# A change to a kernel

A Trainium2 kernel in raw Bass. Each change is traced through the code before it is run; then its result is given, and at the end why.

## The inputs

From the reference program:

~~~python
kernel_name = 'mk_hybrid_d1_jaxref_r8_fc5d6f'
~~~

The reference program's inputs, by name, type and shape:

~~~text
L0_attn_a_x: float32 [1, 2048, 128]
L0_attn_a_adaptive_scale: float32 [16]
L0_attn_a_Wq: float32 [1024, 128]
L0_attn_a_bq: float32 [1024]
L0_attn_a_Wk: float32 [1024, 128]
L0_attn_a_bk: float32 [1024]
L0_attn_a_Wv: float32 [1024, 128]
L0_attn_a_bv: float32 [1024]
L0_attn_a_Wo: float32 [128, 1024]
L0_attn_a_bo: float32 [128]
L0_attn_a_gamma: float32 [128]
L0_attn_a_beta: float32 [128]
L0_attn_b_w_aq: float32 [128, 8, 128]
L0_attn_b_w_ak: float32 [128, 8, 128]
L0_attn_b_w_av: float32 [128, 8, 128]
L0_attn_b_w_ao: float32 [8, 128, 128]
L0_ffn_W1: float32 [128, 512]
L0_ffn_b1: float32 [512]
L0_ffn_W2: float32 [512, 128]
L0_ffn_b2: float32 [128]
~~~

## The kernel

This version passes the check below. Parts that the changes do not touch are left out, as marked.

~~~python
from contextlib import ExitStack
import numpy as np
import concourse.bass as bass
from concourse import mybir
F32 = mybir.dt.float32
F32R = mybir.dt.float32r
F16 = mybir.dt.float16
I32 = mybir.dt.int32
ALU = mybir.AluOpType
ACT = mybir.ActivationFunctionType
X_AXIS = mybir.AxisListType.X
P = 128
T = 2048
D = 128
TILES = T // P
BLK = 512
BLOCKS = T // BLK
BT = BLK // P
EPS = 1e-5
HA, DA = 16, 64
SCALE_A = DA ** -0.5
ITER_A = HA // 2
UNITS_A = 2 * BLOCKS
STEPS_A = TILES // 2
G_A = UNITS_A * STEPS_A
SLOTS_A = 4
# ... lines 27 to 30 left out
WV_AT = 2 * DA + 1
BV_AT = WV_AT + DA
WCOL = BV_AT + DA
V1_AT = 2
V2_AT = V1_AT + DA
VCOL = V2_AT + DA
HB, DB = 8, 128
VB = DB + 1
ITER_B = HB // 2
UNITS_B = 2 * BLOCKS
MASKED = -1e30
INTER = 512
CH = INTER // P
# ... lines 44 to 49 stand in the diff
G_B = 2 * sum(steps_b(q) for q in range(BLOCKS))
def ring_items_a(ul, step, first, last):
    hs, qb = divmod(ul, BLOCKS)
    ahead, at = (1, 2 * step + 4) if step < 6 else (2, 2 * step - 12)
    items = []
    if step == 6 and not (last and ul + 1 == UNITS_A):
        items += [("rows", 1)]
    if not (last and ul + ahead >= UNITS_A):
        items += [("max", ahead, at), ("max", ahead, at + 1)]
# ... lines 59 to 71 left out
    hs, qb = divmod(ul, BLOCKS)
# ... lines 73 to 92 left out
    hs, qb = divmod(ul, BLOCKS)
# ... lines 94 to 101 left out
ROWS_LEAD = BLOCKS + 2 + 16
# ... lines 103 to 118 left out
def build(nc, x, adaptive_scale, Wq, bq, Wk, bk, Wv, bv, Wo, bo, gamma, beta,
          w_aq, w_ak, w_av, w_ao, W1, b1, W2, b2, rope_cos, rope_sin, out):
    ctx = ExitStack()
    with ctx:
        def sb(name, shape, dt=F32):
            return ctx.enter_context(nc.sbuf_tensor(name, shape, dt))
        def pb(name, shape):
            return ctx.enter_context(nc.psum_tensor(name, shape, F32))
        def sem(name):
            return ctx.enter_context(nc.semaphore(name))
        X = sb("X", [P, TILES, D])
        XN = sb("XN", [P, TILES, D])
        XNT = sb("XNT", [P, T])
        VP = sb("VP", [P, 2, TILES, VCOL], F16)
        PAB = sb("PAB", [P, 2 * TILES * VB])
        RAW = sb("RAW", [P, 4 * HA * DA])
# ... lines 135 to 143 stand in the diff
        W1s = sb("W1s", [P, INTER])
        W2s = sb("W2s", [P, CH, D])
        ident = sb("ident", [P, P])
        rowmask = sb("rowmask", [AUX, BT, P])
        bo_b = sb("bo_b", [P, D])
# ... lines 149 to 158 left out
        negmax = sb("negmax", [P, BT])
        negparts = sb("negparts", [P, AUX])
        rden = sb("rden", [P, BT])
        ones_f = sb("ones_f", [P, P])
        vsum = sb("vsum", [P, 1])
        vbound = sb("vbound", [P, 1])
# ... lines 165 to 170 stand in the diff
        QL = [sb(f"QL{i}", [P, T], F32R) for i in range(2)]
        ident_r = sb("ident_r", [P, P], F32R)
        later_keys = sb("later_keys", [P, P], F32R)
        later_keys_t = sb("later_keys_t", [P, P], F32R)
        ones_r = sb("ones_r", [AUX, P], F32R)
        MROW = sb("MROW", [AUX, 2, BLK], F32R)
        wqk_raw = RAW[:, 0:HA * P].rearrange("p (h c) -> p h c", c=P)
        wv_raw = RAW[:, HA * P:HA * P + HA * DA].rearrange("p (j c) -> p j c", c=P)
        wo_raw = RAW[:, HA * P + HA * DA:HA * P + 2 * HA * DA].rearrange("p (j c) -> p j c", c=P)
        braw = F[0:HA, 1, 0:P]
        sraw = F[:, 1, P:P + HA]
        WQK = SHARED[:, 0:HA * WCOL].rearrange("p (h c) -> p h c", c=WCOL)
        WoT = SHARED[:, HA * WCOL:HA * WCOL + 8 * D].rearrange("p (j c) -> p j c", c=D)
        A2 = SHARED[:, HA * WCOL + 8 * D:HA * WCOL + 8 * D + T].rearrange("p (t c) -> p t c", c=D)
        COS = SHARED[:, 0:T]
        SIN = SHARED[:, T:2 * T]
        WAO = SHARED[:, 2 * T:2 * T + HB * D].rearrange("p (h c) -> p h c", c=D)
        WQKB = RAW[:, 0:HB * 2 * DB].rearrange("p (h a c) -> p h a c", a=2, c=DB)
        WVB = RAW[:, HB * 2 * DB:HB * 3 * DB].rearrange("p (h c) -> p h c", c=DB)
        half_ab = SLOTS_A * BLK
        PA = PAB[:, 0:half_ab].bitcast(F16).rearrange("p (s q) -> p s q", s=SLOTS_A)
        PB = PAB[:, half_ab:2 * half_ab].bitcast(F16).rearrange("p (s q) -> p s q", s=SLOTS_A)
        VBS = PAB[:, :].rearrange("p (a t c) -> p a t c", a=2, c=VB)
        PRB = PR[:, 0, :].rearrange("p (s q) -> p s q", s=2)
        MB = VF
        SWAP = PR[:, 1, :].rearrange("p (s q) -> p s q", s=2)
        HID = [VP[:, :, :, :].rearrange("p a t c -> p (a t c)")[:, 0:2 * CH * BLK].bitcast(F32),
               PAB[:, 0:CH * BLK]]
        HID = [h.rearrange("p (j q) -> p j q", j=CH) for h in HID]
        mask_raw = F[:, 0, 0:2 * P].rearrange("p (a c) -> p a c", a=2)
        ST = [pb(f"ST{i}", [P, 2 * BLK]) for i in range(2)]
        RING = [pb(f"RING{i}", [P, BLK]) for i in range(2)]
        OO = pb("OO", [P, 2 * BLK])
        O = [OO[:, 0:BLK], OO[:, BLK:2 * BLK]]
        RING3 = [RING[0], RING[1], O[1]]
        QUARTER = [ST[i // 2][:, (i % 2) * BLK:(i % 2 + 1) * BLK] for i in range(4)]
        SB = [QUARTER[0], QUARTER[1]]
        OB = [(O[0], QUARTER[2]), (O[1], QUARTER[3])]
        x_in = [sem(f"x_in{b}") for b in range(BLOCKS)]
        w_in = sem("w_in")
# ... lines 211 to 214 left out
        const_r = sem("const_r")
        chain = sem("chain")
# ... lines 217 to 219 left out
        rstd_ready = sem("rstd_ready")
        y_applied = sem("y_applied")
        y_ready = sem("y_ready")
        xn_ready = sem("xn_ready")
        xnt_put = sem("xnt_put")
# ... lines 225 to 230 stand in the diff
        wt_act = sem("wt_act")
        wt_dve = sem("wt_dve")
        ones_set = sem("ones_set")
        parts_moved = [sem(f"parts_moved{i}") for i in range(2)]
        p_low_ready = sem("p_low_ready")
# ... lines 236 to 247 left out
        def phase(n):
# ... lines 249 to 255 left out
            s.max_ready = sem(f"max_ready_{n}")
# ... lines 257 to 259 left out
            s.exps = sem(f"exps_{n}")
# ... lines 261 to 263 left out
        sa, sbb = phase("a"), phase("b")
# ... lines 265 to 267 left out
        block = ctx.enter_context(nc.Block())
        @block.sync
        def _(sp):
            xin = x[0].rearrange("(t p) c -> p t c", p=P)
            for b in range(BLOCKS):
                sp.dma_start(X[:, b * BT:(b + 1) * BT, :], xin[:, b * BT:(b + 1) * BT, :]).then_inc(x_in[b], 16)
            sp.dma_start(wqk_raw[0:DA, :, :], Wq.rearrange("(h d) c -> d h c", d=DA)).then_inc(w_in, 16)
            sp.dma_start(wqk_raw[DA:P, :, :], Wk.rearrange("(h d) c -> d h c", d=DA)).then_inc(w_in, 16)
            sp.dma_start(braw[:, 0:DA], bq.rearrange("(h d) -> h d", d=DA)).then_inc(w_in, 16)
            sp.dma_start(braw[:, DA:P], bk.rearrange("(h d) -> h d", d=DA)).then_inc(w_in, 16)
            sp.dma_start(sraw, adaptive_scale.partition_broadcast(P)).then_inc(w_in, 16)
            sp.dma_start(wv_raw, Wv.rearrange("(j p) c -> p j c", p=P)).then_inc(vw_in, 16)
            sp.dma_start(wo_raw, Wo.rearrange("p (j c) -> p j c", c=P)).then_inc(vw_in, 16)
            sp.dma_start(WQK[:, :, BV_AT:WCOL], bv.rearrange("(h d) -> h d", d=DA).partition_broadcast(P)
                         ).then_inc(vw_in, 16)
            for dst, src in ((bo_b, bo), (gamma_b, gamma), (beta_b, beta), (b2_b, b2)):
                sp.dma_start(dst[:, :], src.partition_broadcast(P)).then_inc(c_in, 16)
            sp.dma_start(b1c[:, :], b1.rearrange("(j p) -> p j", p=P), allow_slow_non_contiguous=True
                         ).then_inc(fw_in, 16)
            sp.dma_start(W1s[:, :], W1).then_inc(fw_in, 16)
            sp.dma_start(W2s[:, :, :], W2.rearrange("(j p) n -> p j n", p=P)).then_inc(fw_in, 16)
            wait(sp, wt_put, 8)
            sp.dma_start(WQKB[:, :, 0, :], w_aq).then_inc(bweights, 16)
            sp.dma_start(WQKB[:, :, 1, :], w_ak).then_inc(bweights, 16)
            sp.dma_start(WVB, w_av).then_inc(bweights, 16)
            def move_parts(hs, blk, item, scores_before):
# ... lines 294 to 304 stand in the diff
                head = g // STEPS_A // BLOCKS
                for n, item in ITEMS_A[g]:
                    if item[0] == "project":
                        move_parts((head + 1) % 2, item[1], n, head * BLOCKS * STEPS_A)
            wait(sp, sa.ring_taken, END_A)
            sp.dma_start(COS, rope_cos).then_inc(bweights, 16)
            sp.dma_start(SIN, rope_sin).then_inc(bweights, 16)
            sp.dma_start(WAO, w_ao.rearrange("h d m -> d h m")).then_inc(bweights, 16)
            oout = out[0].rearrange("(t p) c -> p t c", p=P)
            for b in range(BLOCKS):
                wait(sp, x_ready, BLOCKS + b + 1)
                sp.dma_start(oout[:, b * BT:(b + 1) * BT, :], X[:, b * BT:(b + 1) * BT, :]).then_inc(out_done, 16)
            wait(sp, out_done, 16 * BLOCKS)
        @block.gpsimd
        def _(pool):
            tick = [0]
            def link(ins):
                tick[0] += 1
                ins.then_inc(pchain, 1)
                pool.wait_ge(pchain, tick[0])
            link(pool.memset(ident[:, :], 0.0))
            pool.affine_select(out=ident[:, :], in_=ident[:, :], compare_op=ALU.not_equal, fill=1.0, base=0,
                               pattern=[[-1, P]], channel_multiplier=1).then_inc(consts, 1)
            link(pool.memset(mask_raw, 0.0))
# ... lines 329 to 332 left out
            link(pool.memset(rowmask[:, :, :], 0.0))
            for half in range(2):
                ins = pool.affine_select(out=rowmask[:, :, :], in_=rowmask[:, :, :], compare_op=ALU.not_equal,
                                         fill=1.0, base=-half * BT, pattern=[[-1, BT], [0, P]],
                                         channel_multiplier=1)
                if half == 0:
# ... lines 339 to 350 stand in the diff
                vp = VP[:, hs, half * 8:half * 8 + 8, :]
                vf = VF[:, half, :].rearrange("p (t c) -> p t c", c=DA)
                pool.wait_ge(v_high, index + 1)
                pool.tensor_tensor(vp[:, :, V2_AT:VCOL], vf, vp[:, :, V1_AT:V2_AT], ALU.subtract
                                   ).then_inc(v_ready, 1)
            def p_low(step, g):
                pool.wait_ge(sa.exps, g + 1)
                wait(pool, sa.pv, g - SLOTS_A + 1)
                s = step % SLOTS_A
                pool.tensor_tensor(PB[:, s, :], PR[:, step % 2, :], PA[:, s, :], ALU.subtract
                                   ).then_inc(p_low_ready, 1)
            for half in range(2):
                values_rest(0, half, half)
            pool.wait_ge(c_in, 64)
            pool.wait_ge(xnt_put, BLOCKS)
            pool.tensor_tensor(XN[:, :, :], XN[:, :, :], bo_b[:, :].unsqueeze(1).broadcast_to((P, TILES, D)),
                               ALU.add).then_inc(xbo, 1)
            pool.tensor_tensor(X[:, :, :], X[:, :, :], beta_b[:, :].unsqueeze(1).broadcast_to((P, TILES, D)),
                               ALU.add).then_inc(xbo, 1)
            for g in range(ITER_A * G_A):
                u, step = divmod(g, STEPS_A)
                head = u // BLOCKS
                if step == 0 and u % BLOCKS == 0 and head + 1 < HA:
                    pool.tensor_copy(WST[:, (head + 1) % 2, 0:WCOL], WQK[:, head + 1, :]).then_inc(sa.wst_ready, 1)
                for n, item in values_before(g, 2):
                    values_rest((head + 1) % 2, item[1], (head + 1) * 2 + item[1])
                p_low(step, g)
            for b in range(BLOCKS):
                pool.wait_ge(y_applied, b + 1)
                y = XN[:, b * BT:(b + 1) * BT, :]
                pool.tensor_tensor(y, y, gamma_b[:, :].unsqueeze(1).broadcast_to((P, BT, D)), ALU.mult
                                   ).then_inc(y_ready, 1)
            pool.wait_ge(bweights, 16 * 6)
            def stage_b(par, head):
                pool.tensor_copy(WST[:, par, 0:2 * DB], WQKB[:, bass.ds(head, 1), :, :].rearrange(
                    "p z a c -> p (z a c)"))
                pool.tensor_copy(WST[:, par, 2 * DB:3 * DB], WVB[:, bass.ds(head, 1), :].rearrange(
                    "p z c -> p (z c)")).then_inc(sbb.wst_ready, 1)
            stage_b(0, 0)
            def rope_sum_b(j, item):
                pool.wait_ge(sbb.ring_taken, item + 1)
                s = j % 2
                pool.tensor_tensor(F[:, s, :], F[:, s, :], SWAP[:, s, :], ALU.add).then_inc(sbb.rope_summed, 1)
            def low_b(hs, j, index):
                q = slice(j // 2 * BLK, (j // 2 + 1) * BLK)
                high, low = ((QH, QL), (KH, KL))[j % 2]
                pool.wait_ge(sbb.high_ready, index + 1)
                pool.tensor_tensor(low[hs][:, q], F[:, j % 2, :], high[hs][:, q].bitcast(F32),
# ... lines 399 to 406 left out
            def heads_b(it, first=False, last=False):
                k = SKIP if first else 0
                for ul in range(UNITS_B):
                    hs, qb = divmod(ul, BLOCKS)
                    head = it * 2 + hs + 1
                    if qb == 0 and not (last and hs == 1):
                        stage_b(1 - hs, head)
                    for step in range(steps_b(qb)):
                        for item in ring_items_b(ul, step, first, last):
                            if item[0] == "project":
                                rope_sum_b(item[1], LEAD_B - SKIP + it * RING_B + k)
                                low_b(1 - hs, item[1], head * 2 * BLOCKS + item[1])
# ... lines 419 to 424 left out
        def _(act):
            def deviations(n):
                act.wait_ge(var_ready, n + 1)
                slot = n % SLOTS_LN
                act.activation(std[:, slot, :], meanvar[:, slot, :, 1], ACT.Sqrt, bias=eps[:, :]
                               ).then_inc(std_ready, 1)
            def transposed_block(n, bank):
                act.wait_ge(xnt_put, n + 1)
                b = n % BLOCKS
                act.activation(XNT[:, b * BLK:(b + 1) * BLK], bank, ACT.Copy).then_inc(xnt_ready, 1)
# ... lines 435 to 440 stand in the diff
            act.activation(PR[:, 1, :].rearrange("p (h c) -> p h c", c=DA), WQK[:, :, BV_AT:WCOL], ACT.Square,
                           scale=0.125).then_inc(squared, 1)
            for i in range(4, 8):
                act.wait_ge(wt_put, i + 1)
                if i == 4:
                    act.wait_ge(vscale_ready, 2)
                bank = QUARTER[i % 4]
                src4 = bank.rearrange("p (a c) -> p a c", c=P)
                if i < 6:
                    ins = act.activation(WQK[:, (i - 4) * 8:(i - 3) * 8, WV_AT:BV_AT],
                                         bank.rearrange("p (a c) -> p a c", c=DA), ACT.Copy, scale=vup[:, 0:1])
                else:
                    ins = act.activation(WoT[:, (i - 6) * 4:(i - 6) * 4 + 4, :], src4, ACT.Copy,
                                         scale=vdown[:, 0:1])
                ins.then_inc(wt_act, 1)
            for b in range(BLOCKS):
                transposed_block(b, O[b % 2][:, :])
            def values_first(hs, half, item):
                vp = VP[:, hs, half * 8:half * 8 + 8, :]
                vf = VF[:, half, :].rearrange("p (t c) -> p t c", c=DA)
                act.wait_ge(sa.ring_taken, item + 1)
                act.activation(vp[:, :, V1_AT:V2_AT], vf, ACT.Copy).then_inc(v_high, 1)
            for half in range(2):
                values_first(0, half, BLOCKS + half)
            for g in range(ITER_A * G_A):
# ... lines 466 to 474 stand in the diff
                for j in range(CH):
                    n = (r * BLOCKS + b) * CH + j
                    act.wait_ge(hid_put, n + 1)
                    wait(act, ffn_put, r * BLOCKS + b - 1)
                    act.activation(HID[b % 2][:, j, :], QUARTER[j], ACT.Relu, bias=b1c[:, j:j + 1]
# ... lines 480 to 496 left out
            def high_part_b(hs, j, index, scores_before):
# ... lines 498 to 500 left out
                high = (QH, KH)[j % 2]
                act.activation(high[hs][:, q], F[:, j % 2, :], ACT.Copy).then_inc(sbb.high_ready, 1)
# ... lines 503 to 514 left out
            def exps_b(it, first=False, last=False):
# ... lines 516 to 518 left out
                for ul in range(UNITS_B):
# ... lines 520 to 522 left out
                    for step in range(n):
# ... lines 524 to 526 left out
                        act.activation(PRB[:, step % 2, c0:BLK], SB[step % 2][:, c0:BLK], ACT.Exp,
                                       scale=1.0 / DB).then_inc(sbb.exps, 1)
# ... lines 529 to 533 left out
                        if step + 2 < n or spread is not None:
                            act.wait_ge(sbb.exps, g)
                        if step + 2 < n:
                            fill(step % 2, ul % 2, max(0, step + 2 - BT * qb) * P)
                        elif spread is not None:
# ... lines 539 to 560 left out
        def _(dve):
            tick = [0]
            def link(ins):
                ins.then_inc(chain, 1)
                tick[0] += 1
                dve.wait_ge(chain, tick[0])
            def statistics(n, b, src):
                for i in range(BT):
                    ins = dve.bn_stats(stats[:, i, :], src[:, b * BT + i, :])
                link(ins)
# ... lines 571 to 573 left out
            def normalise(n, b, src=X, signal=xn_ready):
# ... lines 575 to 578 left out
                for i in range(BT):
                    ins = dve.tensor_scalar(XN[:, b * BT + i, :], src[:, b * BT + i, :], meanvar[:, slot, i, 0:1],
                                            rstd[:, slot, i:i + 1], ALU.subtract, ALU.mult)
                ins.then_inc(signal, 1)
            dve.memset(eps[:, :], EPS)
            dve.memset(ones_f[:, :], 1.0)
            dve.memset(ones_r[:, :].bitcast(F32), 1.0).then_inc(const_r, 1)
# ... lines 586 to 589 left out
                    dve.wait_ge(x_in[b + 1], 16)
                    dve.wait_ge(var_ready, b + 1)
                    statistics(b + 1, b + 1, X)
                normalise(b, b)
            dve.wait_ge(consts, 3)
# ... lines 595 to 601 stand in the diff
                link(dve.tensor_scalar(vbound[:, :], RING[0][:, 0:1], 1e-30, 1e35, ALU.max, ALU.min))
                link(dve.tensor_scalar(vexp[:, :].bitcast(I32), vbound[:, :].bitcast(I32), 1, 0x7F800000,
                                       ALU.arith_shift_right, ALU.bitwise_and))
                dve.tensor_scalar(vup[:, :].bitcast(I32), vexp[:, :].bitcast(I32), -1.0, float(204 << 23),
                                  ALU.mult, ALU.add).then_inc(vscale_ready, 1)
                dve.tensor_scalar(vdown[:, :].bitcast(I32), vexp[:, :].bitcast(I32), 1.0, float(50 << 23),
# ... lines 608 to 633 stand in the diff
                wait(dve, v_ready, index - 1)
                dve.tensor_tensor(VF[:, half, :].rearrange("p (t c) -> p t c", c=DA),
                                  bank[:, :].rearrange("p (t c) -> p t c", c=DA),
                                  WST[:, hs, BV_AT:WCOL].unsqueeze(1).broadcast_to((P, 8, DA)),
                                  ALU.add).then_inc(sa.ring_taken, 1)
            def take_max(s, bank, item, qt, c, width, chunks, last):
                dve.wait_ge(s.ring_put, item + 1)
                dve.reduce_max(maxes[:, qt, c:c + 1], bank[:, 0:width], X_AXIS).then_inc(s.ring_taken, 1)
                if last:
                    dve.wait_ge(s.ring_taken, item + 1)
                    link(dve.tensor_reduce(negmax[:, :], maxes[:, :, 0:chunks], X_AXIS, ALU.max, negate=True))
# ... lines 645 to 659 stand in the diff
                rows = bank[0:count, 0:P].unsqueeze(1).broadcast_to((count, BT, P))
                dve.tensor_tensor(dst.rearrange("p (a c) -> p a c", c=P), rows, rowmask[0:count, :, :],
                                  ALU.mult).then_inc(s.ring_taken, 1)
            def take_turned(s, bank, item):
                dve.wait_ge(s.ring_put, item + 1)
                dve.tensor_copy(AT[:, :], bank[:, :]).then_inc(s.ring_taken, 1)
            def take_output(s, bank, item, acc, qb):
                dve.wait_ge(s.ring_put, item + 1)
                a = acc[:, qb * BT:(qb + 1) * BT, :]
                dve.tensor_tensor(a, a, bank[:, :].rearrange("p (a c) -> p a c", c=D),
                                  ALU.add).then_inc(s.ring_taken, 1)
            def normalise_a(ul, units_done):
# ... lines 672 to 674 left out
                link(dve.reciprocal(rden[:, :], o[:, :, 0]))
                dve.tensor_tensor(A2[:, qb * BT:(qb + 1) * BT, hs * DA:(hs + 1) * DA], o[:, :, V1_AT:V2_AT],
                                  rden[:, :].unsqueeze(2).broadcast_to((P, BT, DA)), ALU.mult
                                  ).then_inc(a2_ready, 1)
            for blk in range(BLOCKS):
                take_projected_a(0, blk, RING3[blk % 3], blk, blk // 2)
            for half in range(2):
                take_values_a(0, half, RING3[(BLOCKS + half) % 3], BLOCKS + half, half)
# ... lines 683 to 693 stand in the diff
                head, qb = divmod(u, BLOCKS)
                if step == LAG_A and u:
                    normalise_a((u - 1) % UNITS_A, u)
# ... lines 697 to 706 stand in the diff
                        take_values_a((head + 1) % 2, item[1], bank, n, (head + 1) * 2 + item[1])
                    elif item[0] == "turned":
                        take_turned(sa, bank, n)
                    else:
                        take_output(sa, bank, n, XN, (qb - 1) % BLOCKS)
            def settle(*places):
                for i in places:
                    what, b = SETTLE[i]
                    if what == "x":
                        a = X[:, b * BT:(b + 1) * BT, :]
                        dve.wait_ge(y_ready, b + 1)
                        link(dve.tensor_tensor(a, a, XN[:, b * BT:(b + 1) * BT, :], ALU.add))
# ... lines 719 to 732 left out
            take_turned(sa, RING3[(END_A - 2) % 3], END_A - 2)
            normalise_settled(4)
            take_output(sa, RING3[(END_A - 1) % 3], END_A - 1, XN, BLOCKS - 1)
# ... lines 736 to 740 left out
            def take_ffn(r, b):
                dve.wait_ge(ffn_put, r * BLOCKS + b + 1)
                a = X[:, b * BT:(b + 1) * BT, :]
                link(dve.tensor_tensor(a, a, O[1][:, :].rearrange("p (a c) -> p a c", c=D), ALU.add))
                dve.tensor_tensor(a, a, b2_b[:, :].unsqueeze(1).broadcast_to((P, BT, D)), ALU.add
                                  ).then_inc(x_ready, 1)
            def take_projected_b(j, bank, item, index):
# ... lines 748 to 751 left out
                half = DB // 2
                dve.tensor_tensor(F[:, s, :], r[:, :], COS[:, q], ALU.mult)
                dve.tensor_tensor(SWAP[0:half, s, :], r[half:P, :], SIN[0:half, q], ALU.mult)
                dve.tensor_tensor(SWAP[half:P, s, :], r[0:half, :], SIN[half:P, q], ALU.mult
                                  ).then_inc(sbb.ring_taken, 1)
            def normalise_b(ul, steps_done):
# ... lines 758 to 761 left out
                link(dve.reciprocal(rden[:, 3:4], fourth[:, DB:VB]))
                dve.tensor_tensor(AB[:, 0:3, :], o[:, :, 0:DB], rden[:, 0:3].unsqueeze(2).broadcast_to((P, 3, DB)),
                                  ALU.mult)
                dve.tensor_scalar(AB[:, 3, :], fourth[:, 0:DB], rden[:, 3:4], None, ALU.mult
# ... lines 766 to 770 left out
            for b in range(BLOCKS):
# ... lines 772 to 777 left out
                if b >= 2:
                    for j in (2 * b - 4, 2 * b - 3):
                        take_projected_b(j, RING[j % 2], j, j)
# ... lines 781 to 788 left out
            for i in range(BT):
                n = 3 * BLOCKS + i
                take_max(sbb, RING[n % 2], n, i, 0, (i + 1) * P, 1, i == BT - 1)
            take_rows(sbb, RING[(n + 1) % 2], n + 1, MROW[:, 0, :])
            for i, (qt, c) in enumerate(max_items_b(1)):
                n = LEAD_B - 2 - 2 * BT + i
                take_max(sbb, RING[n % 2], n, qt, c, BLK if c < 1 else (qt + 1) * P, 2, i == 2 * BT - 1)
            take_rows(sbb, RING[(LEAD_B - 2) % 2], LEAD_B - 2, MROW[:, 1, :])
# ... lines 797 to 800 left out
            take_spread(0, RING[(LEAD_B - 1) % 2], LEAD_B - 1, 0)
            def body_b(it, first=False, last=False):
                k = SKIP if first else 0
                done = it * G_B
                for ul in range(UNITS_B):
                    hs, qb = divmod(ul, BLOCKS)
                    u = it * UNITS_B + ul
                    for step in range(steps_b(qb)):
                        if step == 1 and not (first and ul == 0):
                            normalise_b((ul - 1) % UNITS_B, done)
                        for item in ring_items_b(ul, step, first, last):
                            n = LEAD_B - SKIP + it * RING_B + k
                            bank = RING[(LEAD_B - SKIP + k) % 2]
# ... lines 814 to 820 left out
                            elif item[0] == "rows":
                                take_rows(sbb, bank, n, MROW[:, item[1] % 2, :])
                            elif item[0] == "spread":
                                take_spread(item[1] % 2, bank, n, done)
                            elif item[0] == "project":
                                take_projected_b(item[1], bank, n, (it * 2 + hs + 1) * 2 * BLOCKS + item[1])
                            elif item[0] == "values":
                                take_values_b(1 - hs, item[1], bank, n)
                            elif item[0] == "turned":
# ... lines 830 to 848 left out
            take_turned(sbb, RING[n % 2], n)
            normalise(4 * BLOCKS + 1, 1)
            take_output(sbb, RING[(n + 1) % 2], n + 1, X, BLOCKS - 1)
# ... lines 852 to 858 left out
        def _(pe):
            def turn_block(n, b, bank):
                for i in range(BT):
                    ins = pe.transpose(bank[:, i * P:(i + 1) * P], XN[:, b * BT + i, :], ident[:, :])
# ... lines 863 to 886 stand in the diff
                wait(pe, xnt_ready, b - 1)
                turn_block(b, b, O[b % 2])
            def claim(s, item):
                wait(pe, s.ring_taken, item - 1)
            def claim_a(item):
                wait(pe, sa.ring_taken, item - RINGS_A + 1)
            def project_a(hs, blk, item, head):
                claim_a(item)
                pe.wait_ge(sa.wst_ready, head + 1)
                pe.matmul(RING3[item % 3][:, :], WST[:, hs, 0:P], XNT[:, blk * BLK:(blk + 1) * BLK], start=True,
                          stop=True).then_inc(sa.ring_put, 1)
            def values_a(hs, half, item, head):
                claim_a(item)
                for t in range(8):
                    m = half * 8 + t
                    ins = pe.matmul(RING3[item % 3][:, t * DA:(t + 1) * DA], XNT[:, m * P:(m + 1) * P],
                                    WST[:, hs, WV_AT:BV_AT], start=True, stop=True)
                ins.then_inc(sa.ring_put, 1)
            def max_a(unit, i, item):
                head, qb = divmod(unit, BLOCKS)
                if i == 0 and qb == 0:
                    for moved in parts_moved:
                        pe.wait_ge(moved, (head + 1) * (BLOCKS // 2) * MOVES * 16)
# ... lines 910 to 916 stand in the diff
                pe.wait_ge(sa.max_ready, unit + 1)
                pe.transpose(RING3[item % 3][0:BT, 0:P], negparts[:, 0:BT], ident[:, :]).then_inc(sa.ring_put, 1)
            def rows(s, bank, item, unit):
                claim(s, item)
                pe.wait_ge(s.max_ready, unit + 1)
                pe.transpose(bank[0:AUX, 0:P], negparts[:, :], ident[:, :]).then_inc(s.ring_put, 1)
            def turned(s, bank, item, src, units_done):
                claim(s, item)
                pe.wait_ge(s.o_taken, units_done)
                for i in range(BT):
                    ins = pe.transpose(bank[:, i * P:(i + 1) * P], src[:, i, :], ident[:, :])
                ins.then_inc(s.ring_put, 1)
            def output(s, bank, item, w, adjacent=True):
                claim(s, item)
                if adjacent:
                    pe.wait_ge(s.ring_taken, item)
                for i in range(BT):
# ... lines 934 to 940 stand in the diff
            for half in range(2):
                values_a(0, half, BLOCKS + half, 0)
            pe.wait_ge(consts, 4)
            for i in range(16):
                max_a(0, i, BLOCKS + 2 + i)
            rows_a(ROWS_LEAD, 0)
            for i in range(4):
                max_a(1, i, ROWS_LEAD + 1 + i)
            def pv_a(g, j):
# ... lines 950 to 956 left out
                for qt in range(BT):
                    at = j * BLK + qt * P
                    high, low = PA[:, step % SLOTS_A, at:at + P], PB[:, step % SLOTS_A, at:at + P]
                    o = O[0][:, qt * V2_AT:(qt + 1) * V2_AT]
                    pe.matmul(o, high, v[:, 0:V2_AT], start=(m == 0 and qt == 0), stop=False, skip_group_check=True)
                    pe.matmul(o[:, V1_AT:V2_AT], high, v[:, V2_AT:VCOL], start=False, stop=False,
                              skip_group_check=True)
                    ins = pe.matmul(o, low, v[:, 0:V2_AT], start=False, stop=(m == TILES - 1),
# ... lines 965 to 967 left out
            def output_a(item, turned_item, pair):
                claim_a(item)
                pe.wait_ge(sa.ring_taken, turned_item + 1)
                for i in range(BT):
                    ins = pe.matmul(RING3[item % 3][:, i * D:(i + 1) * D], AT[:, i * P:(i + 1) * P], WoT[:, pair, :],
                                    start=True, stop=True)
                ins.then_inc(sa.ring_put, 1)
            def turned_a(item, qb, units_done):
                claim_a(item)
                pe.wait_ge(a2_ready, units_done)
                for i in range(BT):
                    ins = pe.transpose(RING3[item % 3][:, i * P:(i + 1) * P], A2[:, qb * BT + i, :], ident[:, :])
                ins.then_inc(sa.ring_put, 1)
            rows_item, turned_item = ROWS_LEAD, None
            def ring_item_a(n, item, u):
                nonlocal rows_item, turned_item
                head, qb = divmod(u, BLOCKS)
                if item[0] == "max":
                    max_a(u + item[1], item[2], n)
                elif item[0] == "rows":
                    rows_a(n, u + 1)
                    rows_item = n
                elif item[0] == "project":
                    project_a((head + 1) % 2, item[1], n, head + 1)
                elif item[0] == "values":
                    values_a((head + 1) % 2, item[1], n, head + 1)
                elif item[0] == "turned":
# ... lines 995 to 998 left out
            for g in range(ITER_A * G_A):
                u, step = divmod(g, STEPS_A)
                head, qb = divmod(u, BLOCKS)
                hs = head % 2
                q = slice(qb * BLK, (qb + 1) * BLK)
                if step == 0:
                    pe.wait_ge(sa.ring_taken, rows_item + 1)
                wait(pe, sa.exps, g - 1)
# ... lines 1007 to 1014 stand in the diff
                for n, item in items[:before]:
                    ring_item_a(n, item, u)
                if g >= LAG_A:
                    if step == LAG_A and qb == 0:
                        pe.wait_ge(v_ready, head * 2 + 2)
# ... lines 1020 to 1032 left out
            def hidden(r, b):
                pe.wait_ge(xnt_ready, (1 if r == 0 else 3) * BLOCKS + b + 1)
                for j in range(CH):
                    wait(pe, hid_ready, (r * BLOCKS + b - 1) * CH + j + 1)
                    pe.matmul(QUARTER[j], W1s[:, j * P:(j + 1) * P], XNT[:, b * BLK:(b + 1) * BLK], start=True,
# ... lines 1038 to 1061 left out
            def project_b(hs, j, bank, item, head):
                claim(sbb, item)
                pe.wait_ge(sbb.wst_ready, head + 1)
                blk = j // 2
                pe.matmul(bank[:, :], WST[:, hs, (j % 2) * DB:(j % 2 + 1) * DB], XNT[:, blk * BLK:(blk + 1) * BLK],
                          start=True, stop=True).then_inc(sbb.ring_put, 1)
            def values_b(hs, part, bank, item, head):
# ... lines 1069 to 1074 left out
            def max_b(hs, qb, i, c, bank, item, head):
                if (i, c) == (0, 0):
                    pe.wait_ge(sbb.operands_ready, head * 2 * BLOCKS + 2 * (qb + 1))
                claim(sbb, item)
                width = BLK if c < qb else (i + 1) * P
                at = qb * BLK + i * P
                if c == qb:
                    pe.matmul(bank[:, i * P:(i + 1) * P], ident_r[:, :], later_keys[:, :], start=True, stop=True)
                pe.matmul(bank[:, 0:width], QH[hs][:, at:at + P], KH[hs][:, c * BLK:c * BLK + width],
# ... lines 1084 to 1115 left out
            def pv_b(ul, step, g, half):
                qb = ul % BLOCKS
                if half == 0:
                    pe.wait_ge(sbb.exps, g + 1)
                for qt in range(max(2 * half, step - BT * qb), 2 * half + 2):
                    bank, at = (OB[ul % 2][0], qt * VB) if qt < 3 else (OB[ul % 2][1], 0)
# ... lines 1122 to 1126 left out
            def body_b(it, first=False, last=False):
                k = SKIP if first else 0
                g = it * G_B
                for ul in range(UNITS_B):
                    hs, qb = divmod(ul, BLOCKS)
                    u = it * UNITS_B + ul
                    head = it * 2 + hs
                    for step in range(steps_b(qb)):
                        pe.wait_ge(sbb.filled, g + 1)
                        keys = slice(step * P, (step + 1) * P)
# ... lines 1137 to 1210 left out
def rope_tables():
    half = DB // 2
# ... lines 1213 to 1234 left out
~~~

## The check

Each version is built for the chip and then run in the instruction-level simulator with its race detector on. The run must end, and the outputs must be finite and agree with the reference within bounds. A version can fail by a data race, a semaphore race, a deadlock, NaN or inf, wrong values, a read of memory that it has not written, or a refusal by the build. The simulator fills memory that was never written with NaN and refuses most reads of bytes that still belong to an earlier tile. The race detector takes semaphore waits and drains, with what follows from them, as order. Queue order serves between TensorE's matmuls and transposes, except in the row-tile case below; on another engine it does not order a compute instruction's write after an earlier compute instruction's read, whatever the distance. It also counts as data races, when nothing orders them, two engines on one PSUM bank and 32-partition quadrant, reads included; two matmuls from different row tiles of one tiling mode into one bank and quadrant; and two Pool instructions in which different Q7 cores both read or both write the same 16 partitions, the cores being counted from each operand's start partition. A wait on an engine's compute instruction covers its earlier compute instructions. Most reads of SBUF or PSUM bytes last written under another tensor's name are refused, padding included.

## Change 1, to the kernel above

~~~diff
--- before.py
+++ after.py
@@ -44,6 +44,7 @@
 SETTLE = [("y", 0), ("y", 1), ("y", 2), ("x", 0), ("x", 1), ("y", 3), ("x", 2), ("x", 3)]
 SLOTS_LN = 8
 LIFT = float(np.log(2.0 ** 8))
+ROW_UNIT = 2.0 ** 15
 AUX = 2 * BT
 def steps_b(qb):
     return BT * (qb + 1)
@@ -135,9 +136,21 @@
         PR = sb("PR", [P, 2, 2 * BLK])
         VF = sb("VF", [P, 2, BLK])
         F = sb("F", [P, 2, BLK])
-        HS = sb("HS", [P, 2, BLK])
+        HS = sb("HS", [P, 2, BLK], F16)
+        LS = sb("LS", [P, 2, BLK], F16)
         WST = sb("WST", [P, 2, 3 * DB])
-        score_scale = sb("score_scale", [P, HA, 2])
+        score0 = sb("score0", [P, HA])
+        biases = sb("biases", [P, HA])
+        bias_squares = sb("bias_squares", [P, HA])
+        qk_sums = sb("qk_sums", [P, HA])
+        qk_parts = sb("qk_parts", [P, 2, HA])
+        qk_bound = sb("qk_bound", [P, 2, HA])
+        qk_exp = sb("qk_exp", [P, 2, HA])
+        qk_up = sb("qk_up", [P, 2, HA])
+        qk_down = sb("qk_down", [P, 2, HA])
+        qk_table = sb("qk_table", [P, HA, 2])
+        exp_scale = sb("exp_scale", [P, HA])
+        lifts = sb("lifts", [P, HA])
         AT = sb("AT", [P, BLK])
         AB = sb("AB", [P, BT, DB])
         SHARED = sb("SHARED", [P, max(HA * WCOL + 8 * D + T, 2 * T + HB * D)])
@@ -165,6 +178,9 @@
         vexp = sb("vexp", [P, 1])
         vup = sb("vup", [P, 1])
         vdown = sb("vdown", [P, 1])
+        with ExitStack() as first_use:
+            KH16, KL16, QH16, QL16 = ([first_use.enter_context(nc.sbuf_tensor(f"{name}16_{i}", [P, T], F16))
+                                       for i in range(2)] for name in ("KH", "KL", "QH", "QL"))
         KH = [sb(f"KH{i}", [P, T], F32R) for i in range(2)]
         KL = [sb(f"KL{i}", [P, T], F32R) for i in range(2)]
         QH = [sb(f"QH{i}", [P, T], F32R) for i in range(2)]
@@ -225,6 +241,9 @@
         xnt_ready = sem("xnt_ready")
         wt_put = sem("wt_put")
         squared = sem("squared")
+        bias_put = sem("bias_put")
+        qk_summed = sem("qk_summed")
+        qk_total_put = sem("qk_total_put")
         vsum_ready = sem("vsum_ready")
         vtotal_put = sem("vtotal_put")
         vscale_ready = sem("vscale_ready")
@@ -294,11 +313,11 @@
                 sp.wait_ge(sa.ring_taken, item + 1)
                 wait(sp, sa.scores, scores_before)
                 q = slice(blk * BLK, (blk + 1) * BLK)
-                high, low = HS[:, blk % 2, :], F[:, blk % 2, :]
-                for dst, src in ((KH[hs][0:DA, q], high[DA:P, :]), (KH[hs][DA:P, q], high[DA:P, :]),
-                                 (QL[hs][0:DA, q], high[0:DA, :]), (QL[hs][DA:P, q], low[0:DA, :]),
-                                 (QH[hs][DA:P, q], high[0:DA, :]), (KL[hs][DA:P, q], low[DA:P, :])):
-                    sp.dma_start(dst.bitcast(F32), src).then_inc(parts_moved[blk % 2], 16)
+                high, low = HS[:, blk % 2, :], LS[:, blk % 2, :]
+                for dst, src in ((KH16[hs][0:DA, q], high[DA:P, :]), (KH16[hs][DA:P, q], high[DA:P, :]),
+                                 (QL16[hs][0:DA, q], high[0:DA, :]), (QL16[hs][DA:P, q], low[0:DA, :]),
+                                 (QH16[hs][DA:P, q], high[0:DA, :]), (KL16[hs][DA:P, q], low[DA:P, :])):
+                    sp.dma_start(dst, src).then_inc(parts_moved[blk % 2], 16)
             for blk in range(BLOCKS):
                 move_parts(0, blk, blk, 0)
             for g in range(ITER_A * G_A):
@@ -339,12 +358,12 @@
                     link(ins)
             ins.then_inc(consts, 1)
             for i in range(2):
-                pool.memset(QH[i][0:DA, :].bitcast(F32), 0.0)
-                link(pool.memset(KL[i][0:DA, :].bitcast(F32), 0.0))
-                ins = pool.memset(KL[i][0:AUX, :].bitcast(F32), 1.0)
+                pool.memset(QH16[i][0:DA, :], 0.0)
+                link(pool.memset(KL16[i][0:DA, :], 0.0))
+                ins = pool.memset(KL16[i][0:BT, :], ROW_UNIT)
             ins.then_inc(consts, 1)
             pool.wait_ge(wt_act, 4)
-            pool.wait_ge(wt_dve, 5)
+            pool.wait_ge(wt_dve, 4)
             pool.tensor_copy(WST[:, 0, 0:WCOL], WQK[:, 0, :]).then_inc(sa.wst_ready, 1)
             pool.memset(VP[:, :, :, 0:V1_AT], 1.0).then_inc(ones_set, 1)
             def values_rest(hs, half, index):
@@ -435,6 +454,10 @@
             act.wait_ge(const_r, 1)
             for b in range(BLOCKS):
                 deviations(b)
+            act.wait_ge(w_in, 80)
+            for half in range(2):
+                act.activation(PAB[:, half * 8 * P:(half + 1) * 8 * P].rearrange("p (h c) -> p h c", c=P),
+                               wqk_raw[:, half * 8:half * 8 + 8, :], ACT.Square, scale=16.0).then_inc(squared, 1)
             act.wait_ge(vw_in, 48)
             act.activation(PR[:, 0, :].rearrange("p (j c) -> p j c", c=P), wv_raw, ACT.Square, scale=16.0
                            ).then_inc(squared, 1)
@@ -466,9 +489,12 @@
                 u, step = divmod(g, STEPS_A)
                 wait(act, p_low_ready, g - 1)
                 act.wait_ge(sa.scores, g + 1)
-                act.activation(PR[:, step % 2, :], ST[step % 2][:, :], ACT.Exp)
+                head = u // BLOCKS
+                scale = exp_scale[:, head:head + 1]
+                act.activation(PR[:, step % 2, :], ST[step % 2][:, :], ACT.Exp, scale=scale)
                 wait(act, sa.pv, g - SLOTS_A + 1)
-                act.activation(PA[:, step % SLOTS_A, :], ST[step % 2][:, :], ACT.Exp).then_inc(sa.exps, 1)
+                act.activation(PA[:, step % SLOTS_A, :], ST[step % 2][:, :], ACT.Exp, scale=scale
+                               ).then_inc(sa.exps, 1)
                 for n, item in values_before(g, 1):
                     values_first((u // BLOCKS + 1) % 2, item[1], n)
             def relus(r, b):
@@ -595,7 +621,42 @@
             dve.tensor_copy(ident_r[:, :], ident[:, :])
             dve.tensor_copy(later_keys[:, :], mask_raw[:, 0, :])
             dve.tensor_copy(later_keys_t[:, :], mask_raw[:, 1, :]).then_inc(const_r, 1)
-            dve.wait_ge(squared, 2)
+            def bound_heads():
+                dve.memset(qk_parts[:, :, :], 0.0)
+                dve.wait_ge(w_in, 80)
+                link(dve.tensor_scalar(score0[:, :], sraw, SCALE_A, None, ALU.mult))
+                dve.wait_ge(bias_put, 1)
+                dve.tensor_tensor(biases[0:DA, :], RING[1][0:DA, 0:HA], score0[0:DA, :], ALU.mult)
+                link(dve.tensor_copy(biases[DA:P, :], RING[1][DA:P, 0:HA]))
+                dve.scalar_tensor_tensor(bias_squares[:, :], biases[:, :], 2.0, biases[:, :], ALU.mult, ALU.mult)
+                dve.wait_ge(squared, 2)
+                link(dve.tensor_reduce(qk_sums[:, :], PAB[:, 0:HA * P].rearrange("p (h c) -> p h c", c=P), X_AXIS,
+                                       ALU.add))
+                for _ in range(2):
+                    link(dve.tensor_tensor(qk_sums[0:DA, :], qk_sums[0:DA, :], score0[0:DA, :], ALU.mult))
+                dve.tensor_tensor(qk_parts[0:DA, 0, :], qk_sums[0:DA, :], bias_squares[0:DA, :], ALU.add
+                                  ).then_inc(qk_summed, 1)
+                dve.tensor_tensor(qk_parts[DA:P, 1, :], qk_sums[DA:P, :], bias_squares[DA:P, :], ALU.add
+                                  ).then_inc(qk_summed, 1)
+            def scale_heads():
+                dve.wait_ge(qk_total_put, 1)
+                total = RING[0][:, 2 * HA:4 * HA].rearrange("p (a h) -> p a h", a=2)
+                link(dve.tensor_scalar(qk_bound[:, :, :], total, 4.0, 1e35, ALU.max, ALU.min))
+                link(dve.tensor_scalar(qk_exp[:, :, :].bitcast(I32), qk_bound[:, :, :].bitcast(I32), 1, 0x7F800000,
+                                       ALU.arith_shift_right, ALU.bitwise_and))
+                dve.tensor_scalar(qk_up[:, :, :].bitcast(I32), qk_exp[:, :, :].bitcast(I32), -1.0,
+                                  float(204 << 23), ALU.mult, ALU.add)
+                link(dve.tensor_scalar(qk_down[:, :, :].bitcast(I32), qk_exp[:, :, :].bitcast(I32), 1.0,
+                                       float(50 << 23), ALU.mult, ALU.add))
+                dve.tensor_tensor(qk_table[:, :, 0], qk_up[:, 0, :], score0[:, :], ALU.mult)
+                link(dve.tensor_copy(qk_table[:, :, 1], qk_up[:, 1, :]))
+                dve.tensor_tensor(exp_scale[:, :], qk_down[:, 0, :], qk_down[:, 1, :], ALU.mult)
+                dve.scalar_tensor_tensor(lifts[:, :], qk_up[:, 0, :], LIFT / ROW_UNIT, qk_up[:, 1, :], ALU.mult,
+                                         ALU.mult)
+                dve.tensor_tensor(WQK[0:DA, :, P], biases[0:DA, :], qk_up[0:DA, 0, :], ALU.mult)
+                link(dve.tensor_tensor(WQK[DA:P, :, P], biases[DA:P, :], qk_up[DA:P, 1, :], ALU.mult))
+            bound_heads()
+            dve.wait_ge(squared, 4)
             dve.tensor_reduce(vsum[:, :], PR[:, :, :], mybir.AxisListType.XY, ALU.add).then_inc(vsum_ready, 1)
             def power_of_two():
                 dve.wait_ge(vtotal_put, 1)
@@ -608,26 +669,20 @@
                                   ALU.mult, ALU.add).then_inc(vscale_ready, 1)
                 dve.wait_ge(vscale_ready, 2)
                 dve.tensor_scalar(WQK[:, :, BV_AT:WCOL], WQK[:, :, BV_AT:WCOL], vup[:, 0:1], None, ALU.mult)
-            dve.memset(score_scale[:, :, 1], 1.0)
-            dve.wait_ge(w_in, 80)
-            link(dve.tensor_scalar(score_scale[:, :, 0], sraw, SCALE_A, None, ALU.mult))
+            scale_heads()
             for i in range(4):
                 dve.wait_ge(wt_put, i + 1)
                 dve.tensor_tensor(WQK[:, i * 4:i * 4 + 4, 0:P].rearrange("p h (a c) -> p h a c", c=DA),
                                   QUARTER[i].rearrange("p (h a c) -> p h a c", a=2, c=DA),
-                                  score_scale[:, i * 4:i * 4 + 4, :].unsqueeze(3).broadcast_to((P, 4, 2, DA)),
+                                  qk_table[:, i * 4:i * 4 + 4, :].unsqueeze(3).broadcast_to((P, 4, 2, DA)),
                                   ALU.mult).then_inc(wt_dve, 1)
             power_of_two()
-            dve.wait_ge(wt_put, 9)
-            dve.tensor_copy(WQK[DA:P, :, P], QUARTER[0][DA:P, 0:HA])
-            dve.tensor_tensor(WQK[0:DA, :, P], QUARTER[0][0:DA, 0:HA], score_scale[0:DA, :, 0], ALU.mult
-                              ).then_inc(wt_dve, 1)
             def take_projected_a(hs, blk, bank, item, batch):
                 dve.wait_ge(sa.ring_put, item + 1)
                 wait(dve, parts_moved[blk % 2], batch * MOVES * 16)
                 bias = WST[:, hs, P:P + 1]
-                link(dve.tensor_scalar(HS[:, blk % 2, :].bitcast(F32R), bank[:, :], bias, None, ALU.add))
-                dve.scalar_tensor_tensor(F[:, blk % 2, :].bitcast(F32R), bank[:, :], bias, HS[:, blk % 2, :],
+                link(dve.tensor_scalar(HS[:, blk % 2, :], bank[:, :], bias, None, ALU.add))
+                dve.scalar_tensor_tensor(LS[:, blk % 2, :], bank[:, :], bias, HS[:, blk % 2, :],
                                          ALU.add, ALU.subtract).then_inc(sa.ring_taken, 1)
             def take_values_a(hs, half, bank, item, index):
                 dve.wait_ge(sa.ring_put, item + 1)
@@ -645,15 +700,15 @@
                     link(dve.tensor_copy(negparts[:, 0:BT].bitcast(F32R), negmax[:, :]))
                     dve.tensor_tensor(negparts[:, BT:AUX], negmax[:, :], negparts[:, 0:BT],
                                       ALU.subtract).then_inc(s.max_ready, 1)
-            def take_max_a(bank, item, i):
+            def take_max_a(bank, item, i, head):
                 dve.wait_ge(sa.ring_put, item + 1)
                 dve.reduce_max(maxes[:, i // BLOCKS, i % BLOCKS:i % BLOCKS + 1], bank[:, :], X_AXIS
                                ).then_inc(sa.ring_taken, 1)
                 if i == 15:
                     dve.wait_ge(sa.ring_taken, item + 1)
                     link(dve.tensor_reduce(negmax[:, :], maxes[:, :, :], X_AXIS, ALU.max, negate=True))
-                    dve.tensor_scalar(negparts[:, 0:BT].bitcast(F32R), negmax[:, :], LIFT, None, ALU.add
-                                      ).then_inc(sa.max_ready, 1)
+                    dve.tensor_scalar(negparts[:, 0:BT], negmax[:, :], 1.0 / ROW_UNIT, lifts[:, head:head + 1],
+                                      ALU.mult, ALU.add).then_inc(sa.max_ready, 1)
             def take_rows(s, bank, item, dst):
                 dve.wait_ge(s.ring_put, item + 1)
                 count = BT if s is sa else AUX
@@ -683,11 +738,11 @@
             dve.wait_ge(consts, 4)
             for i in range(16):
                 n = BLOCKS + 2 + i
-                take_max_a(RING3[n % 3], n, i)
-            take_rows(sa, RING3[ROWS_LEAD % 3], ROWS_LEAD, QH[0][0:BT, 0:BLK])
+                take_max_a(RING3[n % 3], n, i, 0)
+            take_rows(sa, RING3[ROWS_LEAD % 3], ROWS_LEAD, QH16[0][0:BT, 0:BLK])
             for i in range(4):
                 n = ROWS_LEAD + 1 + i
-                take_max_a(RING3[n % 3], n, i)
+                take_max_a(RING3[n % 3], n, i, 0)
             dve.wait_ge(xbo, 2)
             for g in range(ITER_A * G_A):
                 u, step = divmod(g, STEPS_A)
@@ -697,10 +752,10 @@
                 for n, item in ITEMS_A[g]:
                     bank = RING3[n % 3]
                     if item[0] == "max":
-                        take_max_a(bank, n, item[2])
+                        take_max_a(bank, n, item[2], (u + item[1]) // BLOCKS)
                     elif item[0] == "rows":
                         nhead, nqb = divmod(u + 1, BLOCKS)
-                        take_rows(sa, bank, n, QH[nhead % 2][0:BT, nqb * BLK:(nqb + 1) * BLK])
+                        take_rows(sa, bank, n, QH16[nhead % 2][0:BT, nqb * BLK:(nqb + 1) * BLK])
                     elif item[0] == "project":
                         take_projected_a((head + 1) % 2, item[1], bank, n, (head + 1) * (BLOCKS // 2) + item[1] // 2)
                     elif item[0] == "values":
@@ -863,24 +918,24 @@
                 ins.then_inc(xnt_put, 1)
             pe.wait_ge(consts, 1)
             pe.wait_ge(w_in, 80)
-            for i in range(9):
+            pe.transpose(RING[1][:, 0:HA], braw, ident[0:HA, 0:HA]).then_inc(bias_put, 1)
+            for i in range(8):
                 if i == 4:
+                    pe.wait_ge(const_r, 1)
+                    pe.wait_ge(qk_summed, 2)
+                    pe.matmul(RING[0][:, 2 * HA:4 * HA], ones_f[:, :], qk_parts[:, :, :].rearrange("p a h -> p (a h)"),
+                              start=True, stop=True).then_inc(qk_total_put, 1)
                     pe.wait_ge(vw_in, 48)
                     pe.wait_ge(vsum_ready, 1)
                     pe.matmul(RING[0][:, 0:1], ones_f[:, :], vsum[:, :], start=True, stop=True
                               ).then_inc(vtotal_put, 1)
-                if 4 <= i < 8:
+                if i >= 4:
                     pe.wait_ge(wt_dve, i - 3)
-                elif i == 8:
-                    pe.wait_ge(wt_act, 1)
                 bank = QUARTER[i % 4]
-                if i == 8:
-                    ins = pe.transpose(bank[:, 0:HA], braw, ident[0:HA, 0:HA])
-                else:
-                    src = (wqk_raw, wqk_raw, wqk_raw, wqk_raw, wv_raw, wv_raw, wo_raw, wo_raw)[i]
-                    at = (i if i < 4 else i % 2) * 4
-                    for j in range(4):
-                        ins = pe.transpose(bank[:, j * P:(j + 1) * P], src[:, at + j, :], ident[:, :])
+                src = (wqk_raw, wqk_raw, wqk_raw, wqk_raw, wv_raw, wv_raw, wo_raw, wo_raw)[i]
+                at = (i if i < 4 else i % 2) * 4
+                for j in range(4):
+                    ins = pe.transpose(bank[:, j * P:(j + 1) * P], src[:, at + j, :], ident[:, :])
                 ins.then_inc(wt_put, 1)
             for b in range(BLOCKS):
                 pe.wait_ge(xn_ready, b + 1)
@@ -910,7 +965,7 @@
                 claim_a(item)
                 qt, c = divmod(i, BLOCKS)
                 at = qb * BLK + qt * P
-                pe.matmul(RING3[item % 3][:, :], QL[head % 2][:, at:at + P], KH[head % 2][:, c * BLK:(c + 1) * BLK],
+                pe.matmul(RING3[item % 3][:, :], QL16[head % 2][:, at:at + P], KH16[head % 2][:, c * BLK:(c + 1) * BLK],
                           start=True, stop=True).then_inc(sa.ring_put, 1)
             def rows_a(item, unit):
                 claim_a(item)
@@ -934,7 +989,7 @@
                     ins = pe.matmul(bank[:, i * D:(i + 1) * D], AT[:, i * P:(i + 1) * P], w, start=True, stop=True)
                 ins.then_inc(s.ring_put, 1)
             pe.wait_ge(wt_act, 4)
-            pe.wait_ge(wt_dve, 5)
+            pe.wait_ge(wt_dve, 4)
             for blk in range(BLOCKS):
                 pe.wait_ge(xnt_ready, blk + 1 if blk < 2 else BLOCKS)
                 project_a(0, blk, blk, 0)
@@ -1007,8 +1062,8 @@
                 for j in range(2):
                     keys = slice((2 * step + j) * P, (2 * step + j + 1) * P)
                     tile = ST[step % 2][:, j * BLK:(j + 1) * BLK]
-                    pe.matmul(tile, KH[hs][:, keys], QL[hs][:, q], start=True, stop=False)
-                    ins = pe.matmul(tile, KL[hs][:, keys], QH[hs][:, q], start=False, stop=True)
+                    pe.matmul(tile, KH16[hs][:, keys], QL16[hs][:, q], start=True, stop=False)
+                    ins = pe.matmul(tile, KL16[hs][:, keys], QH16[hs][:, q], start=False, stop=True)
                 ins.then_inc(sa.scores, 1)
                 items = ITEMS_A[g]
                 before = max(2, sum(item[0] in ("rows", "max") for n, item in items))
~~~

### Trace

**Step 1, hunks in order.**
- ROW_UNIT = 2^15.
- HS becomes F16 and LS is new; score_scale gives way to small `[P, HA]` tables.
- Eight `*16_*` F16 tensors sit in a nested ExitStack, followed by KH/KL/QH/QL in F32R.
- New semaphores: bias_put, qk_summed, qk_total_put.
- move_parts now moves F16 data.
- Pool memsets the 16-bit tensors and waits `wt_dve` 4, not 5.
- ACT adds two squares into PAB, and Exp takes exp_scale.
- DVE adds bound_heads and scale_heads; the wt_put 9 block is removed.
- take_projected_a, take_max_a and take_rows use the new names.
- PE transposes the biases into RING[1], puts the qk total in RING[0][:, 32:64], and loops 8 times instead of 9.
- PE waits `wt_dve` 4, and its score matmuls use the F16 names.

**Step 2, aliased storage.** The eight F16 tensors take 8 × 4 KiB = 32 KiB, which KH0, KH1, KL0 and KL1 (8 KiB each) can then occupy. Can phase b overwrite KH16_1 while head 15 still reads it? Phase b's high parts are written by ACT in `high_part_b`, after its last phase-a Exp. That Exp waited `act.wait_ge(sa.scores, g + 1)`, so every score matmul, and everything PE had waited for, is behind it. Pool's `low_b` follows `pool.wait_ge(sbb.high_ready, index + 1)`. This closes. In phase a, rows 0:DA of QH16 and KL16 are memset and rows DA:P arrive by DMA; all of KH16 and QL16 arrive by DMA.

**Step 3, ranges.** With exponent e of the bound, up is 2^(77 − floor((e+127)/2)). A projected value is at most 2^((e+1)/2), so the scaled value is at most 2^14.5 ≈ 23170, below 65504. The row value is at most 2^29 / 2^15 = 16384, plus a lift of at most 2^26 · 5.55 / 2^15 ≈ 11356, so it fits F16. The up and down fields sum to 204 + 50 = 254, so their product is 1. Rounding the row shift is common to all keys of a query and cancels. ROW_UNIT is exact in F16. The values hold.

**Step 4, bound_heads.** The qk_parts memset is unlinked, but the next `link(...)` waits on a later DVE instruction and covers it. `biases` is covered by the link on its second half. `bias_squares` is covered by the link on the reduce. The in-place multiplies are each linked. `dve.wait_ge(squared, 2)` matches the two ACT squares into PAB, and the later wait of 4 covers the PR squares. RING[1] is read here, and PE rewrites it in project_a item 1 after `wt_dve` 4, whose increments come later on DVE. That is ordered.

**Step 5, deadlock.** PE puts out bias_put and wt_put 1 to 4 without needing anything from DVE. DVE then reaches qk_summed 2, PE issues the qk total, DVE reaches vsum_ready, and PE issues the v total. DVE proceeds through scale_heads to wt_dve. PE's `const_r` 1 comes from the earlier ones_r memset. No cycle appears.

**Step 6, RING[0].** Two PE matmuls write this bank at i == 4:
`pe.matmul(RING[0][:, 2 * HA:4 * HA], ...).then_inc(qk_total_put, 1)`
then, after `pe.wait_ge(vw_in, 48)` and `pe.wait_ge(vsum_ready, 1)`,
`pe.matmul(RING[0][:, 0:1], ones_f[:, :], vsum[:, :], ...)`.

The DVE order is bound_heads, `dve.wait_ge(squared, 4)`, the reduce that increments vsum_ready, then scale_heads: `dve.wait_ge(qk_total_put, 1)` and a tensor_scalar reading RING[0][:, 32:64].

Does anything hold the second matmul behind that read? PE's last condition is vsum_ready 1, incremented before the read is issued. Does anything hold the read behind the second matmul? DVE waits only for qk_total_put 1, from the first matmul; `vtotal_put` is waited for in power_of_two, after scale_heads. Neither direction has an edge. The columns differ, but the bank and all four quadrants are shared. The Trainium skill's PSUM page says such pairs on different engines collide even at disjoint columns. This is a race on the bank.

**Step 7, the removed block.** The old ninth item ended in the fifth `wt_dve` increment, after power_of_two, so it also covered
`dve.tensor_scalar(WQK[:, :, BV_AT:WCOL], WQK[:, :, BV_AT:WCOL], vup[:, 0:1], ...)`.
That instruction carries no increment. The four remaining `wt_dve` increments come from the loop before power_of_two. Pool waits `wt_act` 4 and `wt_dve` 4, then runs `pool.tensor_copy(WST[:, 0, 0:WCOL], WQK[:, 0, :])`, which reads BV_AT:WCOL.

Could `wt_act` 4 cover the scaling? ACT waits for vscale_ready 2, which is incremented by the two instructions before the scaling. PE's wt_put 5 to 8 need only wt_dve 1 to 4. So ACT can reach 4 with the scaling unfinished. Pool's read and DVE's write of WQK are unordered: a second race, and the values bias might also be copied unscaled.

**Step 8, remaining places.** Bias columns WQK[:, :, P] are written and linked before the wt_dve loop, so Pool sees them. LS and HS reuse waits for parts_moved as HS and F did. F16 by F16 matmul into fp32 PSUM is legal. Space changes little: HS plus LS equals the old HS, and the tables add about 1 KiB per partition; the total cannot be formed from the printed lines.

**Step 9, weighing.** The arithmetic, the aliasing and the progress of all engines hold. Two pairs lack order on every schedule: PE's v-total matmul against DVE's read of RING[0], and Pool's copy against DVE's scaling of WQK. The RING[0] pair comes first in the setup. The forecast is a data race reported by the detector, with the PSUM bank pair most likely met first.

Verdict before the run: it fails with a data race (chance of passing: 3 in 100).

### Result

The version failed with a data race.

~~~text
PsumBankConflict: PSUM bank conflict (core 0): PE WRITE(RING0) and the earlier DVE READ(RING0) both use PSUM bank 4, partitions 0-31, and nothing orders them: the earlier instruction is DVE instruction #70 and engine PE is only synchronized with DVE instructions through #69.
Prior Instruction I-7229 : DVE TensorScalarPtr wait:S[qk_total_put]>=1 out=[dt.float32@qk_bound_set:[[32, 128], [1, 32]]] in=[dt.float32@RING0_set+32:[[512, 128], [1, 32]], 4, 100000000000000000000000000000000000] op0=AluOpType.max reverse0=False op1=AluOpType.min reverse1=False apply_transpose=False is_tensor_scalar_addr=False is_scalar_tensor_tensor=False is_tensor_tensor_scan=False negate_second_output=False  update:S[chain]++1
Current Instruction I-12536 :  PE Matmult wait:S[vsum_ready]>=1 out=[dt.float32@RING0_set:[[512, 128], [1, 1]]] in=[dt.float32@vsum_set:[[1, 128], [1, 1]], dt.float32@ones_f_set:[[128, 128], [1, 128]]] start_tensor_calc=True stop_tensor_calc=True tile_size=(128, 128) tile_position=(0, 0)  update:S[vtotal_put]++1
~~~

## Trying a fix

Step 6 found it: DVE instruction #70 reads `RING0_set+32` while PE, held only by `vsum_ready` from #69, rewrites bank 4. PE needs a later DVE increment, `wt_dve` 1. Step 7's unordered WQK bias scaling is mended too, by restoring its fifth increment and Pool's wait.

~~~diff
--- before.py
+++ after.py
@@ -364,5 +364,5 @@
             ins.then_inc(consts, 1)
             pool.wait_ge(wt_act, 4)
-            pool.wait_ge(wt_dve, 4)
+            pool.wait_ge(wt_dve, 5)
             pool.tensor_copy(WST[:, 0, 0:WCOL], WQK[:, 0, :]).then_inc(sa.wst_ready, 1)
             pool.memset(VP[:, :, :, 0:V1_AT], 1.0).then_inc(ones_set, 1)
@@ -669,5 +669,6 @@
                                   ALU.mult, ALU.add).then_inc(vscale_ready, 1)
                 dve.wait_ge(vscale_ready, 2)
-                dve.tensor_scalar(WQK[:, :, BV_AT:WCOL], WQK[:, :, BV_AT:WCOL], vup[:, 0:1], None, ALU.mult)
+                dve.tensor_scalar(WQK[:, :, BV_AT:WCOL], WQK[:, :, BV_AT:WCOL], vup[:, 0:1], None, ALU.mult
+                                  ).then_inc(wt_dve, 1)
             scale_heads()
             for i in range(4):
@@ -928,4 +929,5 @@
                     pe.wait_ge(vw_in, 48)
                     pe.wait_ge(vsum_ready, 1)
+                    pe.wait_ge(wt_dve, 1)
                     pe.matmul(RING[0][:, 0:1], ones_f[:, :], vsum[:, :], start=True, stop=True
                               ).then_inc(vtotal_put, 1)
~~~

The first `wt_dve` increment follows `scale_heads` and needs only `qk_total_put` and `wt_put` 1, both already issued by PE, so no cycle arises. The fifth follows `power_of_two`, whose `vtotal_put` does not depend on Pool, and orders the copy into WST. PE's project_a write of RING[0] stays behind the `vbound` read through `wt_act` 4 and `vscale_ready`. What remains is a fault in left-out lines, such as the aliased F16 storage or the accuracy bounds. Chance of passing: 85 in 100.

The patched version passed the check.

The run confirms an order for every pair the detector checks; the patched version was not run on a chip. The patch cures the fault: the v total now comes after `scale_heads` and after the first product into `WQK`, which is later than the read of `RING[0]` alone requires. The WQK hunks are unproven alone. "needs only" is false: DVE also waits for `bias_put` 1 and ACT's `squared` 4. "does not depend on Pool" is false: `pe.wait_ge(consts, 1)`; only Pool's later wait is uninvolved.

## Why change 1 failed

The rule for the bank, from the Trainium skill's PSUM page, is that TensorE and VectorE must be kept apart by bank and quadrant, not by column. Before the change the printed setup had only the v total in RING[0], and DVE's read of it was behind `vtotal_put`. For WQK the rule is that a wait covers nothing later than the increment it counts; the old fifth `wt_dve` increment came after the scaling.

On a chip. The bank pair is exposed too: the PSUM page measures `PSUM_COLLISION` and wrong data for a TensorE write against a VectorE read of one bank and quadrant. Both instructions become ready when the reduce ends, so overlap is plausible (not run).

The trace in hindsight. Step 6 decided it: it named the matmul, the read and both missing directions.

Step 3 holds in what was recounted: the scaled maximum 2^14.5 ≈ 23170, the lift 2048 · 5.545 ≈ 11356 and the fields 204 + 50 = 254. In step 8, the tables take 1152 B less the removed 128 B, which is 1024 B.

Step 7's second race, Pool's copy against DVE's scaling of `WQK[:, :, BV_AT:WCOL]`, is not in the message, but the printed lines support it. The step's "need only wt_dve 1 to 4" is too narrow: before wt_put 5 PE also waits for `const_r` 1, `qk_summed` 2, `vw_in` 48 and `vsum_ready` 1. None of these waits for the scaling, so the race stands. The patched version does not have it: the scaling increments `wt_dve` and Pool waits for 5. PE may still wait for 4, since its `wt_act` 4 carries DVE's read of the v total through `vscale_ready`.

Step 2 rested partly on left-out lines of phase b. The patched version keeps the same aliasing and passed.

To carry over. When a change adds a second result to a PSUM bank, check that every other engine's access to the first is ordered before or after the second matmul wherever the two share a 32-partition quadrant, disjoint columns included. When a block that carried the last increment is removed, list which earlier instructions that increment also covered.
